# A change to a kernel

A Trainium2 kernel in Tile for eight cores. Each change is traced through the code before it is run; then its result is given, and at the end why.

## The reference

~~~python
import numpy as np
import jax
import jax.numpy as jnp
def _softmax(x, axis=-1):
    return jax.nn.softmax(x, axis=axis)
def _gelu(x):
    return jax.nn.gelu(x, approximate=True)
def _silu(x):
    return jax.nn.silu(x)
def _sigmoid(x):
    return jax.nn.sigmoid(x)
def _layernorm(x, axis=-1, eps=1e-05):
    m = jnp.mean(x, axis=axis, keepdims=True)
    v = jnp.var(x, axis=axis, keepdims=True)
    return (x - m) / jnp.sqrt(v + eps)
def _scatter_add(tgt, idx, src, axis=0):
    return tgt.at[idx].add(src)
def _segment_sum(src, seg, n):
    return jax.ops.segment_sum(src, seg, n)
kernel_name = 'mk_seq_postln_d1_jaxref_r4_1a40e1'
def setup_float32(seed: int=0):
    np.random.seed(seed)
    _w = jnp.asarray
    def _L0_attn_setup():
        import jax, jax.numpy as jnp
        import numpy as np
        import math
        B, N, E, D = (4, 2048, 256, 64)
        key = jax.random.key(0)
        kx, kq, kk, kv, ko = jax.random.split(key, 5)
        x = jax.random.normal(kx, (B, N, E), dtype=jnp.float32)
        wq = jnp.sign(jax.random.normal(kq, (D, E), dtype=jnp.float32)) / math.sqrt(E)
        wk = jnp.sign(jax.random.normal(kk, (D, E), dtype=jnp.float32)) / math.sqrt(E)
        wv = jnp.sign(jax.random.normal(kv, (D, E), dtype=jnp.float32)) / math.sqrt(E)
        wo = jnp.sign(jax.random.normal(ko, (E, D), dtype=jnp.float32)) / math.sqrt(D)
        return {'x': x, 'wq': wq, 'wk': wk, 'wv': wv, 'wo': wo}
    _L0_attn_in = _L0_attn_setup()
    def _L0_ffn_setup():
        import jax, jax.numpy as jnp
        import numpy as np
        D_IN, D_HID = (256, 1024)
        def _ternary(key, shape):
            return jax.random.randint(key, shape, -1, 2).astype(jnp.float32)
        def _tlin(x, w, s):
            return jnp.einsum('bsi,oi->bso', x, w) * s
        key = jax.random.key(0)
        ks = jax.random.split(key, 12)
        inv = lambda fan: 1.0 / np.sqrt(fan).astype(np.float32)
        return {'x': jax.random.normal(ks[0], (4, 512, D_IN), dtype=jnp.float32), 'w1_w': _ternary(ks[1], (D_HID, D_IN)), 'w1_s': jax.random.uniform(ks[2], (D_HID,), dtype=jnp.float32) * inv(D_IN), 'w2_w': _ternary(ks[3], (D_HID, D_IN)), 'w2_s': jax.random.uniform(ks[4], (D_HID,), dtype=jnp.float32) * inv(D_IN), 'h1_w': _ternary(ks[5], (D_HID, D_HID)), 'h1_s': jax.random.uniform(ks[6], (D_HID,), dtype=jnp.float32) * inv(D_HID), 'h2_w': _ternary(ks[7], (D_HID, D_HID)), 'h2_s': jax.random.uniform(ks[8], (D_HID,), dtype=jnp.float32) * inv(D_HID), 'w3_w': _ternary(ks[9], (D_IN, D_HID)), 'w3_s': jax.random.uniform(ks[10], (D_IN,), dtype=jnp.float32) * inv(D_HID)}
    _L0_ffn_in = _L0_ffn_setup()
    _d = {'L0_attn_x': _L0_attn_in['x'], 'L0_attn_wq': _L0_attn_in['wq'], 'L0_attn_wk': _L0_attn_in['wk'], 'L0_attn_wv': _L0_attn_in['wv'], 'L0_attn_wo': _L0_attn_in['wo'], 'L0_ffn_w1_w': _L0_ffn_in['w1_w'], 'L0_ffn_w1_s': _L0_ffn_in['w1_s'], 'L0_ffn_w2_w': _L0_ffn_in['w2_w'], 'L0_ffn_w2_s': _L0_ffn_in['w2_s'], 'L0_ffn_h1_w': _L0_ffn_in['h1_w'], 'L0_ffn_h1_s': _L0_ffn_in['h1_s'], 'L0_ffn_h2_w': _L0_ffn_in['h2_w'], 'L0_ffn_h2_s': _L0_ffn_in['h2_s'], 'L0_ffn_w3_w': _L0_ffn_in['w3_w'], 'L0_ffn_w3_s': _L0_ffn_in['w3_s']}
    _x0 = _d['L0_attn_x']
    _d['L0_attn_x'] = jax.random.normal(jax.random.fold_in(jax.random.key(0), 1), (1, 4096, 256), dtype=_x0.dtype)
    del _x0
    return _d
def reference_float32(L0_attn_x, L0_attn_wq, L0_attn_wk, L0_attn_wv, L0_attn_wo, L0_ffn_w1_w, L0_ffn_w1_s, L0_ffn_w2_w, L0_ffn_w2_s, L0_ffn_h1_w, L0_ffn_h1_s, L0_ffn_h2_w, L0_ffn_h2_s, L0_ffn_w3_w, L0_ffn_w3_s):
    def _L0_attn_ref(x, wq, wk, wv, wo):
        import jax, jax.numpy as jnp
        import numpy as np
        import math
        B, N, E, D = (4, 2048, 256, 64)
        Q = jnp.einsum('bne,de->bnd', x, wq)
        K = jnp.einsum('bne,de->bnd', x, wk)
        V = jnp.einsum('bne,de->bnd', x, wv)
        energy = jnp.einsum('bnd,bne->bde', K, V)
        context = jnp.einsum('bnd,bde->bne', Q, energy)
        context = context * jnp.asarray(math.sqrt(3.0 / D), dtype=context.dtype)
        out = jnp.einsum('bnd,ed->bne', context, wo)
        return out
    def _L0_ffn_ref(x, w1_w, w1_s, w2_w, w2_s, h1_w, h1_s, h2_w, h2_s, w3_w, w3_s):
        import jax, jax.numpy as jnp
        import numpy as np
        D_IN, D_HID = (256, 1024)
        def _ternary(key, shape):
            return jax.random.randint(key, shape, -1, 2).astype(jnp.float32)
        def _tlin(x, w, s):
            return jnp.einsum('bsi,oi->bso', x, w) * s
        h = jax.nn.silu(_tlin(x, w1_w, w1_s)) * _tlin(x, w2_w, w2_s)
        h = jax.nn.gelu(_tlin(h, h1_w, h1_s), approximate=False)
        h = jax.nn.gelu(_tlin(h, h2_w, h2_s), approximate=False)
        return _tlin(h, w3_w, w3_s)
    x = L0_attn_x
    x = _layernorm(x + _L0_attn_ref(x, L0_attn_wq, L0_attn_wk, L0_attn_wv, L0_attn_wo), axis=-1)
    x = _layernorm(x + _L0_ffn_ref(x, L0_ffn_w1_w, L0_ffn_w1_s, L0_ffn_w2_w, L0_ffn_w2_s, L0_ffn_h1_w, L0_ffn_h1_s, L0_ffn_h2_w, L0_ffn_h2_s, L0_ffn_w3_w, L0_ffn_w3_s), axis=-1)
    return x
_drawn_inputs = setup_float32
def setup_float32(seed=0):
    import zlib
    import numpy as np
    out = dict(_drawn_inputs(seed))
    spreads = {}
    factors = {'L0_ffn_w1_w': 8.0,
     'L0_ffn_w1_s': 8.0,
     'L0_ffn_w2_w': 8.0,
     'L0_ffn_w2_s': 8.0,
     'L0_ffn_h1_w': 8.0,
     'L0_ffn_h1_s': 8.0,
     'L0_ffn_h2_w': 8.0,
     'L0_ffn_h2_s': 8.0,
     'L0_ffn_w3_w': 8.0,
     'L0_ffn_w3_s': 8.0}
    for name, (base, spread) in spreads.items():
        noise = np.random.default_rng([zlib.crc32(name.encode()), seed]).standard_normal(out[name].shape)
        drawn = base * np.exp(spread * noise) if base else spread * noise
        out[name] = jnp.asarray(drawn.astype(out[name].dtype))
    for name, factor in factors.items():
        out[name] = (out[name] * factor).astype(out[name].dtype)
    return out
def setup_inputs():
    return {k: jnp.asarray(v).astype(jnp.bfloat16) for k, v in setup_float32(0).items()}
def reference(**inputs):
    out = reference_float32(**{k: v.astype(jnp.float32) for k, v in inputs.items()})
    return jax.tree.map(lambda v: v.astype(jnp.bfloat16), out)
~~~

## The kernel

This version passes the check below.

~~~python
import math
from contextlib import ExitStack
import concourse.bass as bass
from concourse import mybir
from concourse.libnrt import PhysicalAddress, get_dma_mask_from_physical, logical_to_physical_core_id
BF = mybir.dt.bfloat16
F32 = mybir.dt.float32
ACT = mybir.ActivationFunctionType
ALU = mybir.AluOpType
ENG = mybir.EngineType
ALL8 = ("core_a", "core_b", "hbm")
GROUPS = [list(range(8))]
EPS = 1e-5
PIECES = [(0, 2), (2, 1), (3, 1)]
PARTS = [(0, [1, 2, 3, 4, 5, 6, 7]), (1, [1, 2, 3, 4, 5, 6, 7]), (2, [1, 2, 3]), (2, [4, 5, 6, 7])]
def input_shard_spec():
    return {
        "L0_attn_x": (None, ALL8, None),
        "L0_ffn_w1_w": (ALL8, None),
        "L0_ffn_w2_w": (ALL8, None),
        "L0_ffn_h1_w": (ALL8, None),
        "L0_ffn_h2_w": (ALL8, None),
        "L0_ffn_w3_w": (None, ALL8),
    }
def kernel(tc, ins, outs):
    nc = tc.nc
    with ExitStack() as ctx:
        _body(ctx, tc, nc, ins, outs[0])
def _body(ctx, tc, nc, ins, out):
    sb = ctx.enter_context(tc.sbuf_pool(name="sb", bufs=1))
    hp = ctx.enter_context(tc.sbuf_pool(name="hp", bufs=3))
    ps = ctx.enter_context(tc.psum_pool(name="ps", bufs=1))
    banks = ps.tile([128, 8, 512], F32, name="banks")
    def bank(i, dt=F32):
        return banks[:, i, :] if dt == F32 else banks[:, i, :].bitcast(dt)
    def tile(name, shape, dt=BF):
        return sb.tile(shape, dt, name=name, tag=name)
    x_sb = tile("x_sb", [128, 4, 256])
    wkv = tile("wkv", [128, 256])
    wq = tile("wq", [64, 256])
    wo = tile("wo", [128, 2, 64])
    w12 = tile("w12", [128, 2, 256])
    h1n = tile("h1n", [128, 1024])
    h2n = tile("h2n", [128, 1024])
    w3n = tile("w3n", [128, 2, 128])
    sc_in = tile("sc_in", [34, 128])
    nc.sync.dma_start(out=x_sb[:], in_=ins["L0_attn_x"][0, :, :].rearrange("(p t) e -> p t e", t=4))
    nc.sync.dma_start(out=wkv[0:64, :], in_=ins["L0_attn_wk"][:, :])
    nc.sync.dma_start(out=wkv[64:128, :], in_=ins["L0_attn_wv"][:, :])
    nc.sync.dma_start(out=wq[:], in_=ins["L0_attn_wq"][:, :])
    nc.sync.dma_start(out=wo[:], in_=ins["L0_attn_wo"].rearrange("(c p) d -> p c d", p=128))
    nc.sync.dma_start(out=w12[:, 0], in_=ins["L0_ffn_w1_w"][:, :])
    nc.sync.dma_start(out=w12[:, 1], in_=ins["L0_ffn_w2_w"][:, :])
    nc.sync.dma_start(out=h1n[:], in_=ins["L0_ffn_h1_w"][:, :])
    for i, k in enumerate(["w1_s", "w2_s", "h1_s", "h2_s"]):
        nc.sync.dma_start(out=sc_in[i * 8 : i * 8 + 8, :], in_=ins["L0_ffn_" + k].rearrange("(m p) -> m p", p=128))
    nc.sync.dma_start(out=sc_in[32:34, :], in_=ins["L0_ffn_w3_s"].rearrange("(m p) -> m p", p=128))
    e_all = tile("e_all", [128, 256])
    w12_all = tile("w12_all", [128, 8, 512])
    h1_all = tile("h1_all", [128, 8, 1024])
    h2_all = tile("h2_all", [128, 8, 1024])
    w3_all = tile("w3_all", [128, 8, 256])
    fins = [tile(f"fin{i}", [128, len(ranks), PIECES[p][1] * 256]) for i, (p, ranks) in enumerate(PARTS)]
    shared = [e_all[:], w12_all[:], h1_all[:], h2_all[:], w3_all[:]] + [f[:] for f in fins]
    ctx.enter_context(tc.manual_schedule(engines={ENG.PE, ENG.DVE, ENG.Activation}))
    zero = tile("zero", [128, 512])
    nc.vector.memset(zero[:], 0.0)
    eps = tile("eps", [128, 1], F32)
    nc.vector.memset(eps[:], EPS)
    reps = tile("reps", [128, 1], F32)
    nc.vector.memset(reps[:], math.sqrt(EPS) / 16)
    mhalf = tile("mhalf", [128, 1], F32)
    nc.vector.memset(mhalf[:], -0.5)
    warm = tile("warm", [128, 1], F32)
    nc.scalar.activation(warm[:], eps[:], ACT.Sqrt)
    ident = tile("ident", [128, 128])
    nc.gpsimd.memset(ident[:], 0.0)
    nc.gpsimd.affine_select(out=ident[:], in_=ident[:], pattern=[[-1, 128]], compare_op=ALU.not_equal,
                            fill=1.0, base=0, channel_multiplier=1)
    cen = tile("cen", [128, 2, 256])
    nc.gpsimd.memset(cen[:], -1.0 / 256)
    for c in range(2):
        nc.gpsimd.affine_select(out=cen[:, c], in_=cen[:, c], pattern=[[-1, 256]], compare_op=ALU.not_equal,
                                fill=255.0 / 256, base=128 * c, channel_multiplier=1)
    sel = tile("sel", [64, 4, 8, 16])
    nc.gpsimd.tensor_copy(sel[:], ident[0:64, 0:64].rearrange("p (h o d) -> p h o d", h=4, o=1).to_broadcast([64, 4, 8, 16]))
    pid = nc.sync.partition_id()
    cc = ctx.enter_context(tc.collective(replica_groups=GROUPS, shared_outs=shared, sems=5 + len(PARTS)))
    def gather(sem, every, mine, repeat="R p f -> S p R f"):
        inc = cc.remote_dma_broadcast_einops(every[:], mine[:], remote_sem=sem, repeat=repeat)
        cc.wait_inc(sem, inc, acquire=[every[:]])
    def dummy(n, i):
        p = bank(i)
        for _ in range(n):
            nc.tensor.matmul(p, lhsT=zero[:, 0:128], rhs=zero[:], start=True, stop=True)
    dummy(5, 7)
    xT = tile("xT", [128, 2, 512])
    wkvT = tile("wkvT", [128, 2, 128])
    wqT = tile("wqT", [128, 2, 64])
    def x_transpose(t):
        p = bank(t, BF)
        for c in range(2):
            nc.tensor.transpose(p[:, c * 128 : (c + 1) * 128], x_sb[:, t, c * 128 : (c + 1) * 128], ident[:])
        copy = nc.vector.tensor_copy if t % 2 == 0 else nc.scalar.copy
        copy(xT[:, :, t * 128 : (t + 1) * 128], p[:, 0:256].rearrange("p (c r) -> p c r", c=2))
    x_transpose(0)
    x_transpose(1)
    p = bank(4, BF)
    for c in range(2):
        nc.tensor.transpose(p[:, c * 128 : (c + 1) * 128], wkv[:, c * 128 : (c + 1) * 128], ident[:])
    nc.vector.tensor_copy(wkvT[:], p[:, 0:256].rearrange("p (c k) -> p c k", c=2))
    x_transpose(2)
    x_transpose(3)
    p = bank(5, BF)
    for c in range(2):
        nc.tensor.transpose(p[:, c * 64 : (c + 1) * 64], wq[:, c * 128 : (c + 1) * 128], ident[0:64, 0:64])
    nc.scalar.copy(wqT[:], p[:, 0:128].rearrange("p (c k) -> p c k", c=2))
    kv = tile("kv", [128, 4, 128])
    def kv_rows(t, p):
        for c in range(2):
            nc.tensor.matmul(p, lhsT=xT[:, c, t * 128 : (t + 1) * 128], rhs=wkvT[:, c, :], start=(c == 0), stop=(c == 1))
    p = bank(6)
    kv_rows(0, p[:, 0:128])
    kv_rows(1, p[:, 128:256])
    nc.vector.tensor_copy(kv[:, 0:2], p[:, 0:256].rearrange("p (t k) -> p t k", t=2))
    p = bank(7)
    kv_rows(2, p[:, 0:128])
    nc.scalar.copy(kv[:, 2], p[:, 0:128])
    p = bank(4)
    kv_rows(3, p[:, 0:128])
    nc.scalar.copy(kv[:, 3], p[:, 0:128])
    e_ps = [bank(0), bank(1)]
    for i in range(2):
        nc.tensor.matmul(e_ps[i][0:16, 0:128], lhsT=zero[:, 0:16], rhs=zero[:, 0:128], start=True, stop=False)
    p = bank(5)
    wocT = tile("wocT", [64, 256])
    for c in range(2):
        nc.tensor.matmul(p[0:64, 0:256], lhsT=wo[:, c, :], rhs=cen[:, c, :], start=(c == 0), stop=(c == 1))
    nc.vector.tensor_scalar(wocT[:], p[0:64, 0:256], math.sqrt(3.0 / 64), None, ALU.mult)
    for t in range(4):
        for hi in range(4):
            nc.tensor.matmul(e_ps[hi // 2][0:16, hi % 2 * 64 : hi % 2 * 64 + 64], lhsT=kv[:, t, 64 + hi * 16 : 80 + hi * 16],
                             rhs=kv[:, t, 0:64], start=False, stop=(t == 3 and hi % 2 == 1))
    e_sb = tile("e_sb", [16, 256])
    nc.vector.tensor_copy(e_sb[:, 0:128], e_ps[0][0:16, 0:128])
    nc.scalar.copy(e_sb[:, 128:256], e_ps[1][0:16, 0:128])
    gather(cc.sems[0], e_all, e_sb, "R p f -> S (R p) f")
    p12 = bank(3, BF)
    for w in range(2):
        for c in range(2):
            j = w * 2 + c
            nc.tensor.transpose(p12[:, j * 128 : (j + 1) * 128], w12[:, w, c * 128 : (c + 1) * 128], ident[:])
    w12_mine = tile("w12_mine", [128, 512])
    nc.scalar.copy(w12_mine[:], p12[:, 0:512])
    gather(cc.sems[1], w12_all, w12_mine)
    woR = tile("woR", [128, 4, 256])
    for half in range(2):
        p = bank((2, 6)[half])
        for j in range(2):
            nc.tensor.matmul(p[:, j * 256 : (j + 1) * 256], lhsT=sel[:, half * 2 + j].rearrange("p r d -> p (r d)"),
                             rhs=wocT[:], start=True, stop=True)
        copy = nc.scalar.copy if half else nc.vector.tensor_copy
        copy(woR[:, half * 2 : half * 2 + 2], p.rearrange("p (h e) -> p h e", h=2))
    p = bank(7)
    for c in range(2):
        nc.tensor.matmul(p[0:64, :], lhsT=wqT[:, c, :], rhs=xT[:, c, :], start=(c == 0), stop=(c == 1))
    qT = tile("qT", [64, 512])
    nc.vector.tensor_copy(qT[:], p[0:64, :])
    nc.vector.memset(h2n[0:1, 0:1], 0.0)
    nc.vector.memset(w3n[0:1, 0, 0:1], 0.0)
    nc.sync.dma_start(out=h2n[:], in_=ins["L0_ffn_h2_w"][:, :])
    nc.sync.dma_start(out=w3n[:], in_=ins["L0_ffn_w3_w"].rearrange("(c p) k -> p c k", p=128))
    y_ps = [bank(i) for i in (4, 5, 2, 3)]
    def y_from_x(t):
        for c in range(2):
            nc.tensor.matmul(y_ps[t][:, 0:256], lhsT=xT[:, c, t * 128 : (t + 1) * 128], rhs=cen[:, c, :],
                             start=(c == 0), stop=False)
    y_from_x(0)
    y_from_x(1)
    b_ps = [bank(0), bank(1)]
    b_sb = tile("b_sb", [64, 256])
    for i in range(2):
        for hi in range(4):
            nc.tensor.matmul(b_ps[i][0:64, 0:128], lhsT=e_all[:, hi * 64 : (hi + 1) * 64],
                             rhs=woR[:, hi, i * 128 : (i + 1) * 128], start=(hi == 0), stop=(hi == 3))
    nc.vector.tensor_copy(b_sb[:, 0:128], b_ps[0][0:64, 0:128])
    nc.scalar.copy(b_sb[:, 128:256], b_ps[1][0:64, 0:128])
    y_from_x(2)
    y_from_x(3)
    for t in range(4):
        nc.tensor.matmul(y_ps[t][:, 0:256], lhsT=qT[:, t * 128 : (t + 1) * 128], rhs=b_sb[:], start=False, stop=True)
    h1_ps = bank(6, BF)
    for k in range(8):
        nc.tensor.transpose(h1_ps[:, k * 128 : (k + 1) * 128], h1n[:, k * 128 : (k + 1) * 128], ident[:])
    s_ps = bank(7, BF)
    nc.tensor.transpose(s_ps[:, 0:34], sc_in[:], ident[0:34, 0:34])
    x1T = tile("x1T", [128, 2, 512])
    x1 = tile("x1", [128, 4, 256])
    mv = tile("mv", [128, 4, 2], F32)
    sd = tile("sd", [128, 4], F32)
    rs = tile("rs", [128, 4], F32)
    scale = tile("scale", [128, 34], F32)
    def squares(t):
        junk = hp.tile([128, 256], BF, name="junk")
        nc.scalar.activation(junk[:], y_ps[t][:, 0:256], ACT.Square, scale=1.0 / 16, accum_out=mv[:, t, 1:2])
    def moments(t):
        st = hp.tile([128, 6], F32, name="st")
        nc.vector.bn_stats(st[:], y_ps[t][:, 0:256])
        nc.vector.bn_aggr(mv[:, t, :], st[:])
    def deviations(pair):
        a = pair * 2
        nc.scalar.activation(sd[:, a : a + 2], mv[:, a : a + 2, 1], ACT.Sqrt, bias=eps[:])
    def normalize(pair):
        a, b = pair * 2, pair * 2 + 1
        nc.vector.reciprocal(rs[:, a : b + 1], sd[:, a : b + 1])
        nc.vector.tensor_scalar(x1[:, b], y_ps[b][:, 0:256], rs[:, b : b + 1], None, ALU.mult)
        nc.scalar.mul(x1[:, a], y_ps[a][:, 0:256], rs[:, a : a + 1])
    x1_banks = [(0, 1), (4, 5)]
    def transposes(pair):
        for c in range(2):
            p = bank(x1_banks[pair][c], BF)
            for t in (pair * 2, pair * 2 + 1):
                o = t % 2 * 128
                nc.tensor.transpose(p[:, o : o + 128], x1[:, t, c * 128 : (c + 1) * 128], ident[:])
            copy = nc.scalar.copy if c else nc.vector.tensor_copy
            copy(x1T[:, c, pair * 256 : pair * 256 + 256], p[:, 0:256])
    squares(0)
    moments(1)
    squares(2)
    deviations(0)
    moments(3)
    deviations(1)
    normalize(0)
    normalize(1)
    nc.vector.tensor_copy(scale[:], s_ps[:, 0:34])
    transposes(0)
    transposes(1)
    h1_mine = tile("h1_mine", [128, 1024])
    nc.vector.tensor_copy(h1_mine[:], h1_ps)
    gather(cc.sems[2], h1_all, h1_mine)
    h = tile("h", [128, 8, 512])
    order = [2, 3, 7, 0, 1, 4]
    def up(half, m):
        rows = slice(half * 256, half * 256 + 256)
        p = bank(order[(half * 8 + m) % 6]).rearrange("p (w r) -> p w r", w=2)
        for w in range(2):
            for c in range(2):
                nc.tensor.matmul(p[:, w], lhsT=w12_all[:, m, (w * 2 + c) * 128 : (w * 2 + c + 1) * 128],
                                 rhs=x1T[:, c, rows], start=(c == 0), stop=(c == 1))
        s = hp.tile([128, 256], BF, name="silu")
        nc.scalar.activation(s[:], p[:, 0], ACT.Silu, scale=scale[:, m : m + 1])
        nc.vector.scalar_tensor_tensor(h[:, m, rows], p[:, 1], scale[:, 8 + m : 9 + m], s[:], ALU.mult, ALU.mult)
    for m in range(8):
        up(0, m)
    h2_ps = bank(5, BF)
    for k in range(8):
        nc.tensor.transpose(h2_ps[:, k * 128 : (k + 1) * 128], h2n[:, k * 128 : (k + 1) * 128], ident[:])
    h2_mine = tile("h2_mine", [128, 1024])
    for m in range(8):
        up(1, m)
        if m in (1, 4):
            o = (m // 4) * 512
            nc.vector.tensor_copy(h2_mine[:, o : o + 512], h2_ps[:, o : o + 512])
    gather(cc.sems[3], h2_all, h2_mine)
    g1 = tile("g1", [128, 8, 512])
    def mid(m):
        p = bank(m % 4)
        for k in range(8):
            nc.tensor.matmul(p, lhsT=h1_all[:, m, k * 128 : (k + 1) * 128], rhs=h[:, k], start=(k == 0), stop=(k == 7))
        nc.scalar.activation(g1[:, m], p, ACT.Gelu, scale=scale[:, 16 + m : 17 + m])
    mid(0)
    w3s = tile("w3s", [128, 2, 128])
    for c in range(2):
        nc.vector.tensor_scalar(w3s[:, c], w3n[:, c], scale[:, 32 + c : 33 + c], None, ALU.mult)
    p = bank(7)
    for c in range(2):
        nc.tensor.matmul(p[:, 0:256], lhsT=w3s[:, c, :], rhs=cen[:, c, :], start=(c == 0), stop=(c == 1))
    w3_mine = tile("w3_mine", [128, 256])
    nc.vector.tensor_copy(w3_mine[:], p[:, 0:256])
    gather(cc.sems[4], w3_all, w3_mine)
    for m in range(1, 8):
        mid(m)
    g2 = tile("g2", [128, 8, 512])
    o_sb = tile("o_sb", [128, 4, 256])
    fout = out[0].rearrange("(r p t) e -> p r t e", r=8, p=128)
    def low(piece, m):
        t0, n = PIECES[piece]
        rows = slice(t0 * 128, (t0 + n) * 128)
        p = bank(m % 4)
        for k in range(8):
            nc.tensor.matmul(p[:, 0 : n * 128], lhsT=h2_all[:, m, k * 128 : (k + 1) * 128], rhs=g1[:, k, rows],
                             start=(k == 0), stop=(k == 7))
        nc.scalar.activation(g2[:, m, rows], p[:, 0 : n * 128], ACT.Gelu, scale=scale[:, 24 + m : 25 + m])
    def down(t, last):
        cols = slice(t * 128, (t + 1) * 128)
        y, n = (banks[:, 4:6, 0:128], 128) if last else (banks[:, 6 + t % 2 : 7 + t % 2, 0:256], 256)
        parts = [(y[:, i], i * n) for i in range(256 // n)]
        for c in range(2):
            for p, o in parts:
                nc.tensor.matmul(p, lhsT=x1T[:, c, cols], rhs=cen[:, c, o : o + n], start=(c == 0), stop=False)
        for k in range(8):
            for p, o in parts:
                nc.tensor.matmul(p, lhsT=g2[:, k, cols], rhs=w3_all[:, k, o : o + n], start=False, stop=(k == 7))
        var = hp.tile([128, 2], F32, name="var")
        rstd = hp.tile([128, 1], F32, name="rstd")
        if last:
            junk = hp.tile([128, 2, 128], BF, name="junk2")
            nc.scalar.activation(junk[:], y, ACT.Square, scale=1.0 / 16, bias=reps[:], accum_out=var[:, 1:2])
        else:
            st = hp.tile([128, 6], F32, name="st")
            nc.vector.bn_stats(st[:], parts[0][0])
            nc.vector.bn_aggr(var[:], st[:])
            nc.vector.tensor_scalar(var[:, 1:2], var[:, 1:2], EPS, None, ALU.add)
        nc.gpsimd.tensor_tensor(rstd[:], var[:, 1:2], mhalf[:], ALU.pow)
        for i, (p, o) in enumerate(parts):
            dst = o_sb[:, t, o : o + n]
            if i == 0:
                nc.vector.tensor_scalar(dst, p, rstd[:], None, ALU.mult)
            else:
                nc.scalar.mul(dst, p, rstd[:])
    def send(piece):
        t0, n = PIECES[piece]
        mine = o_sb[:, t0 : t0 + n].rearrange("p t e -> p (t e)")
        nc.sync.dma_start(out=fout[:, 0, t0 : t0 + n, :], in_=o_sb[:, t0 : t0 + n, :], cond=(pid == 0))
        groups = [i for i, (p, _) in enumerate(PARTS) if p == piece]
        for arm in tc.SwitchCoreId([ENG.Pool], n=512):
            rank = arm.logical % 8
            for i in groups:
                ranks = PARTS[i][1]
                if rank == 0:
                    cc.wait_inc(cc.sems[5 + i], sum(_route(arm, r)[1] for r in ranks), acquire=[fins[i][:]])
                elif rank in ranks:
                    to, _, mask = _route(arm, rank)
                    cc.remote_dma(fins[i][:, rank - ranks[0], :], mine, remote_sem=cc.sems[5 + i], pid=to.pnc,
                                  routing_id=to.rid, dma_engine_mask=mask)
        for i in groups:
            ranks = PARTS[i][1]
            nc.sync.dma_start(out=fout[:, ranks[0] : ranks[-1] + 1, t0 : t0 + n, :],
                              in_=fins[i][:].rearrange("p r (t e) -> p r t e", e=256), cond=(pid == 0))
    last = len(PIECES) - 1
    for piece in range(last + 1):
        for m in range(8):
            low(piece, m)
            if m == 0 and piece:
                t0, n = PIECES[piece - 1]
                for t in range(t0, t0 + n):
                    down(t, False)
                send(piece - 1)
    t0, n = PIECES[last]
    for t in range(t0, t0 + n):
        down(t, True)
    send(last)
def _route(arm, rank):
    first = arm.logical - arm.logical % 8
    here = logical_to_physical_core_id(first + rank, arm.node_id_4, trn_type="TRN2")
    there = logical_to_physical_core_id(first, arm.node_id_4, trn_type="TRN2")
    mask = get_dma_mask_from_physical(here, there)
    return PhysicalAddress.from_phys(there, node_id=arm.node_id_4), bin(mask).count("1"), mask
~~~

## The check

Each version is built for the chip and then run in the instruction-level simulator with its race detector on. The run must end, and the outputs must be finite and agree with the reference within bounds. A version can fail by a data race, a semaphore race, a deadlock, NaN or inf, wrong values, a read of memory that it has not written, or a refusal by the build. The simulator fills memory that was never written with NaN and refuses most reads of bytes that still belong to an earlier tile. Tile gives a tile its slot at its first write; tiles of one tag take their slots in the order in which the code first writes them, while other ready work may be reordered; a deadlock over slots is found when the kernel is built.

## Change 1, to the kernel above

~~~diff
--- before.py
+++ after.py
@@ -47,8 +47,8 @@
     nc.sync.dma_start(out=x_sb[:], in_=ins["L0_attn_x"][0, :, :].rearrange("(p t) e -> p t e", t=4))
     nc.sync.dma_start(out=wkv[0:64, :], in_=ins["L0_attn_wk"][:, :])
     nc.sync.dma_start(out=wkv[64:128, :], in_=ins["L0_attn_wv"][:, :])
+    nc.sync.dma_start(out=wo[:], in_=ins["L0_attn_wo"].rearrange("(c p) d -> p c d", p=128))
     nc.sync.dma_start(out=wq[:], in_=ins["L0_attn_wq"][:, :])
-    nc.sync.dma_start(out=wo[:], in_=ins["L0_attn_wo"].rearrange("(c p) d -> p c d", p=128))
     nc.sync.dma_start(out=w12[:, 0], in_=ins["L0_ffn_w1_w"][:, :])
     nc.sync.dma_start(out=w12[:, 1], in_=ins["L0_ffn_w2_w"][:, :])
     nc.sync.dma_start(out=h1n[:], in_=ins["L0_ffn_h1_w"][:, :])
@@ -82,8 +82,9 @@
     for c in range(2):
         nc.gpsimd.affine_select(out=cen[:, c], in_=cen[:, c], pattern=[[-1, 256]], compare_op=ALU.not_equal,
                                 fill=255.0 / 256, base=128 * c, channel_multiplier=1)
-    sel = tile("sel", [64, 4, 8, 16])
-    nc.gpsimd.tensor_copy(sel[:], ident[0:64, 0:64].rearrange("p (h o d) -> p h o d", h=4, o=1).to_broadcast([64, 4, 8, 16]))
+    wo_rep = tile("wo_rep", [128, 2, 4, 8, 16])
+    for c in range(2):
+        nc.gpsimd.tensor_copy(wo_rep[:, c], wo[:, c, :].rearrange("p (h o d) -> p h o d", h=4, o=1).to_broadcast([128, 4, 8, 16]))
     pid = nc.sync.partition_id()
     cc = ctx.enter_context(tc.collective(replica_groups=GROUPS, shared_outs=shared, sems=5 + len(PARTS)))
     def gather(sem, every, mine, repeat="R p f -> S p R f"):
@@ -111,10 +112,6 @@
     nc.vector.tensor_copy(wkvT[:], p[:, 0:256].rearrange("p (c k) -> p c k", c=2))
     x_transpose(2)
     x_transpose(3)
-    p = bank(5, BF)
-    for c in range(2):
-        nc.tensor.transpose(p[:, c * 64 : (c + 1) * 64], wq[:, c * 128 : (c + 1) * 128], ident[0:64, 0:64])
-    nc.scalar.copy(wqT[:], p[:, 0:128].rearrange("p (c k) -> p c k", c=2))
     kv = tile("kv", [128, 4, 128])
     def kv_rows(t, p):
         for c in range(2):
@@ -129,14 +126,13 @@
     p = bank(4)
     kv_rows(3, p[:, 0:128])
     nc.scalar.copy(kv[:, 3], p[:, 0:128])
+    p = bank(5, BF)
+    for c in range(2):
+        nc.tensor.transpose(p[:, c * 64 : (c + 1) * 64], wq[:, c * 128 : (c + 1) * 128], ident[0:64, 0:64])
+    nc.scalar.copy(wqT[:], p[:, 0:128].rearrange("p (c k) -> p c k", c=2))
     e_ps = [bank(0), bank(1)]
     for i in range(2):
         nc.tensor.matmul(e_ps[i][0:16, 0:128], lhsT=zero[:, 0:16], rhs=zero[:, 0:128], start=True, stop=False)
-    p = bank(5)
-    wocT = tile("wocT", [64, 256])
-    for c in range(2):
-        nc.tensor.matmul(p[0:64, 0:256], lhsT=wo[:, c, :], rhs=cen[:, c, :], start=(c == 0), stop=(c == 1))
-    nc.vector.tensor_scalar(wocT[:], p[0:64, 0:256], math.sqrt(3.0 / 64), None, ALU.mult)
     for t in range(4):
         for hi in range(4):
             nc.tensor.matmul(e_ps[hi // 2][0:16, hi % 2 * 64 : hi % 2 * 64 + 64], lhsT=kv[:, t, 64 + hi * 16 : 80 + hi * 16],
@@ -157,10 +153,14 @@
     for half in range(2):
         p = bank((2, 6)[half])
         for j in range(2):
-            nc.tensor.matmul(p[:, j * 256 : (j + 1) * 256], lhsT=sel[:, half * 2 + j].rearrange("p r d -> p (r d)"),
-                             rhs=wocT[:], start=True, stop=True)
-        copy = nc.scalar.copy if half else nc.vector.tensor_copy
-        copy(woR[:, half * 2 : half * 2 + 2], p.rearrange("p (h e) -> p h e", h=2))
+            for c in range(2):
+                nc.tensor.matmul(p[:, j * 256 : (j + 1) * 256], lhsT=wo_rep[:, c, half * 2 + j].rearrange("p r d -> p (r d)"),
+                                 rhs=cen[:, c, :], start=(c == 0), stop=(c == 1))
+        dst, src = woR[:, half * 2 : half * 2 + 2], p.rearrange("p (h e) -> p h e", h=2)
+        if half == 0:
+            nc.vector.tensor_scalar(dst, src, math.sqrt(3.0 / 64), None, ALU.mult)
+        else:
+            nc.scalar.mul(dst, src, math.sqrt(3.0 / 64))
     p = bank(7)
     for c in range(2):
         nc.tensor.matmul(p[0:64, :], lhsT=wqT[:, c, :], rhs=xT[:, c, :], start=(c == 0), stop=(c == 1))
@@ -176,7 +176,6 @@
             nc.tensor.matmul(y_ps[t][:, 0:256], lhsT=xT[:, c, t * 128 : (t + 1) * 128], rhs=cen[:, c, :],
                              start=(c == 0), stop=False)
     y_from_x(0)
-    y_from_x(1)
     b_ps = [bank(0), bank(1)]
     b_sb = tile("b_sb", [64, 256])
     for i in range(2):
@@ -185,15 +184,21 @@
                              rhs=woR[:, hi, i * 128 : (i + 1) * 128], start=(hi == 0), stop=(hi == 3))
     nc.vector.tensor_copy(b_sb[:, 0:128], b_ps[0][0:64, 0:128])
     nc.scalar.copy(b_sb[:, 128:256], b_ps[1][0:64, 0:128])
+    def y_from_attention(t):
+        nc.tensor.matmul(y_ps[t][:, 0:256], lhsT=qT[:, t * 128 : (t + 1) * 128], rhs=b_sb[:], start=False, stop=True)
+    y_from_x(1)
     y_from_x(2)
+    y_from_attention(0)
+    y_from_attention(1)
     y_from_x(3)
-    for t in range(4):
-        nc.tensor.matmul(y_ps[t][:, 0:256], lhsT=qT[:, t * 128 : (t + 1) * 128], rhs=b_sb[:], start=False, stop=True)
+    y_from_attention(2)
+    y_from_attention(3)
     h1_ps = bank(6, BF)
     for k in range(8):
         nc.tensor.transpose(h1_ps[:, k * 128 : (k + 1) * 128], h1n[:, k * 128 : (k + 1) * 128], ident[:])
     s_ps = bank(7, BF)
     nc.tensor.transpose(s_ps[:, 0:34], sc_in[:], ident[0:34, 0:34])
+    dummy(3, 0)
     x1T = tile("x1T", [128, 2, 512])
     x1 = tile("x1", [128, 4, 256])
     mv = tile("mv", [128, 4, 2], F32)
@@ -224,47 +229,52 @@
                 nc.tensor.transpose(p[:, o : o + 128], x1[:, t, c * 128 : (c + 1) * 128], ident[:])
             copy = nc.scalar.copy if c else nc.vector.tensor_copy
             copy(x1T[:, c, pair * 256 : pair * 256 + 256], p[:, 0:256])
-    squares(0)
-    moments(1)
-    squares(2)
-    deviations(0)
-    moments(3)
-    deviations(1)
-    normalize(0)
-    normalize(1)
-    nc.vector.tensor_copy(scale[:], s_ps[:, 0:34])
-    transposes(0)
-    transposes(1)
-    h1_mine = tile("h1_mine", [128, 1024])
-    nc.vector.tensor_copy(h1_mine[:], h1_ps)
-    gather(cc.sems[2], h1_all, h1_mine)
     h = tile("h", [128, 8, 512])
-    order = [2, 3, 7, 0, 1, 4]
-    def up(half, m):
-        rows = slice(half * 256, half * 256 + 256)
-        p = bank(order[(half * 8 + m) % 6]).rearrange("p (w r) -> p w r", w=2)
+    up_banks = [2, 3, 7, 0, 1, 4]
+    def up_matmuls(half, m):
+        p = bank(up_banks[(half * 8 + m) % 6]).rearrange("p (w r) -> p w r", w=2)
         for w in range(2):
             for c in range(2):
                 nc.tensor.matmul(p[:, w], lhsT=w12_all[:, m, (w * 2 + c) * 128 : (w * 2 + c + 1) * 128],
-                                 rhs=x1T[:, c, rows], start=(c == 0), stop=(c == 1))
+                                 rhs=x1T[:, c, half * 256 : half * 256 + 256], start=(c == 0), stop=(c == 1))
+        return p
+    def up_gate(half, m, p):
         s = hp.tile([128, 256], BF, name="silu")
         nc.scalar.activation(s[:], p[:, 0], ACT.Silu, scale=scale[:, m : m + 1])
-        nc.vector.scalar_tensor_tensor(h[:, m, rows], p[:, 1], scale[:, 8 + m : 9 + m], s[:], ALU.mult, ALU.mult)
-    for m in range(8):
-        up(0, m)
+        nc.vector.scalar_tensor_tensor(h[:, m, half * 256 : half * 256 + 256], p[:, 1], scale[:, 8 + m : 9 + m], s[:],
+                                       ALU.mult, ALU.mult)
+    h1_mine = tile("h1_mine", [128, 1024])
+    squares(0)
+    squares(1)
+    deviations(0)
+    moments(2)
+    normalize(0)
+    moments(3)
+    deviations(1)
+    nc.vector.tensor_copy(h1_mine[:, 0:512], h1_ps[:, 0:512])
+    transposes(0)
+    p0 = up_matmuls(0, 0)
+    normalize(1)
+    nc.vector.tensor_copy(h1_mine[:, 512:1024], h1_ps[:, 512:1024])
+    gather(cc.sems[2], h1_all, h1_mine)
+    nc.vector.tensor_copy(scale[:], s_ps[:, 0:34])
+    transposes(1)
+    up_gate(0, 0, p0)
+    for m in range(1, 8):
+        up_gate(0, m, up_matmuls(0, m))
     h2_ps = bank(5, BF)
     for k in range(8):
         nc.tensor.transpose(h2_ps[:, k * 128 : (k + 1) * 128], h2n[:, k * 128 : (k + 1) * 128], ident[:])
     h2_mine = tile("h2_mine", [128, 1024])
     for m in range(8):
-        up(1, m)
+        up_gate(1, m, up_matmuls(1, m))
         if m in (1, 4):
             o = (m // 4) * 512
             nc.vector.tensor_copy(h2_mine[:, o : o + 512], h2_ps[:, o : o + 512])
     gather(cc.sems[3], h2_all, h2_mine)
     g1 = tile("g1", [128, 8, 512])
     def mid(m):
-        p = bank(m % 4)
+        p = bank((1, 2, 3, 0)[m % 4])
         for k in range(8):
             nc.tensor.matmul(p, lhsT=h1_all[:, m, k * 128 : (k + 1) * 128], rhs=h[:, k], start=(k == 0), stop=(k == 7))
         nc.scalar.activation(g1[:, m], p, ACT.Gelu, scale=scale[:, 16 + m : 17 + m])
~~~

### Trace

1. The hunks, in the diff's order.
 - The load of `wo` moves ahead of `wq`.
 - `sel` goes away. `wo_rep` [128, 2, 4, 8, 16] BF is filled from `wo` by two gpsimd copies.
 - The `wq` transposes (bank 5) move after `kv_rows(3)`. `wocT` and its bank 5 matmuls go.
 - `woR` is built in banks 2 and 6 from `wo_rep` and `cen`, two matmuls per region. The scale is applied on evacuation.
 - `y_from_x(1)` moves after the `b_sb` copies. `y_from_attention` is interleaved with `y_from_x` on banks 4, 5, 2, 3.
 - `dummy(3, 0)` is added on bank 0.
 - `up` splits into `up_matmuls` and `up_gate`. The layernorm sequence is reordered, and `h1_mine` is copied in halves.
 - `mid` uses banks 1, 2, 3, 0.

2. Are the gpsimd copies legal, and are their inputs written? `wo[:, c, :]` is [128, 64], viewed as h=4, o=1, d=16 and broadcast to [128, 4, 8, 16]. That matches `wo_rep[:, c]`. Both sides are SBUF. `wo` is written by its DMA under the same name before the copy in code order, and Tile makes the wait. `wo_rep` costs 2·4·8·16·2 = 2048 bytes per partition, against 1024 for `sel` and 512 for `wocT` removed, so growth is 512 bytes.

3. Does `woR` keep its meaning? Before, row (r, d) of head group hi was row hi·16+d of √(3/64)·woᵀ·cen, selected by `sel`. Now `lhsT=wo_rep[:, c, hi]` has columns (r, d) holding `wo[:, c, hi*16+d]`, and c = 0, 1 sums both halves of the rows with `cen[:, c]`. `tensor_scalar` and `nc.scalar.mul` both apply √(3/64). The result is the same apart from one rounding fewer. Within bank 2, j=0 finishes both of its matmuls before j=1 uses `start=True`, so clearing the bank's written bits harms no open sum. The Trainium skill's PSUM page warns of that only for groups open together.

4. Bank 5: `wqT` now comes from bank 5 after `kv_rows(3)`. Its next writer is `y_from_x(1)`, later in code than `nc.scalar.copy(wqT[:], ...)`. The reader of `wqT` is the bank 7 matmul for `qT`, also later. With `wocT` gone, nothing else stands in bank 5 between them.

5. The y groups: `y_from_x(0)` opens bank 4, then 1 opens bank 5 and 2 opens bank 2. `y_from_attention(0)` and `(1)` close banks 4 and 5. `y_from_x(3)` opens bank 3, and attention closes 2 and 3. Each group has its own bank. Bank 2's earlier content went to `woR[:, 0:2]`, and bank 3's `p12` went to `w12_mine`; both copies precede in code. All four sums get x and attention terms.

6. `dummy(3, 0)` overwrites bank 0. The last value there was `b_ps[0]`, copied to `b_sb[:, 0:128]` before. The next use is `transposes(0)` with c=0, which writes columns 0:256 before reading them. No value is lost.

7. Statistics: `squares(1)` replaces `moments(1)`, writing `mv[:, 1, 1:2]`, the only field `deviations(0)` reads of tile 1. Rows of y are centred by `cen` and the centred `woR`, so the mean square equals the variance. `moments(2)` and `moments(3)` write `mv[:, 2]` and `mv[:, 3]` before `deviations(1)`. `junk` and `st` rotate over three slots with short uses.

8. Bank walk through the reordered sequence, with `y_ps = [bank(i) for i in (4, 5, 2, 3)]`:
 - `squares(0)` and `squares(1)` read banks 4 and 5; `moments(2)` reads bank 2.
 - `normalize(0)` reads banks 5 and 4 into `x1[:, 1]` and `x1[:, 0]`.
 - `moments(3)` reads bank 3; `deviations(1)` reads no bank, only `mv` and `eps`.
 - `transposes(0)` writes banks 0 and 1, and fills `x1T[:, :, 0:256]`.
 - `p0 = up_matmuls(0, 0)` takes `up_banks[(0*8+0) % 6]` = `up_banks[0]` = 2.
 - `normalize(1)` then runs with a=2, b=3 and reads `y_ps[3]` (bank 3) and `y_ps[2]` (bank 2).

9. Does `up_matmuls(0, 0)` truly destroy `y_ps[2]`? It writes `p[:, w]` for w = 0, 1, that is columns 0:256 and 256:512 of bank 2, on all 128 partitions, with `start=(c == 0)`. The first matmul of each w overwrites. `y_ps[2][:, 0:256]` is exactly the w=0 region. Afterwards `nc.scalar.mul(x1[:, a], y_ps[a][:, 0:256], rs[:, a : a + 1])` with a=2 reads it. Nothing copied the unnormalized tile 2 elsewhere; `moments(2)` kept only its statistics.

10. Could tracing order rescue it? Dependencies follow code order over the tile's accesses: the matmul is a write, the later `scalar.mul` a read after that write. Tile therefore makes the read wait for the overwrite, and PE, DVE and Activation are under `manual_schedule`. The access is ordered, so there is no race or bank collision, and the wrong bytes are read every time. Previously both `normalize` calls preceded every `up`, so bank 2 was free.

11. What does the wrong tile do? `x1[:, 2]` becomes the w1 product of hidden block 0 with rows 0:256, times `rs[:, 2]`. These are finite values, written by real matmuls. `transposes(1)` carries them into `x1T[:, :, 256:384]`; `down(2)` uses them as residual, and `up_matmuls(1, m)` as ffn input. Token tile t=2 on each core, a quarter of the output rows, is unrelated to the reference. Magnitudes grow perhaps a hundredfold in x1, far inside the fp32/bf16 range, and the last layernorm rescales them.

12. Is there a cycle? `up_matmuls(0, 0)` needs `x1T` half 0 and `w12_all`. `normalize(1)` waits on it, and it waits on nothing of `normalize(1)`. `up_gate(0, 0, p0)` reads bank 2 after that, and bank 2 is next written at flat index 6, behind this gate. No cycle appears.

13. Remaining places. `h1_mine` halves 0:512 and 512:1024 cover the tile before `gather(cc.sems[2], ...)`. `scale` is copied from bank 7 before `up_gate(0, 0)`, and bank 7 is rewritten by up index 2, later. `transposes(1)` writes banks 4 and 5 after both were read. In `mid`, the last ups (indices 10 to 15) use 1, 4, 2, 3, 7, 0, and their gates precede in code; banks 1, 2, 3, 0 are reused with readers before them. The w3 matmul takes bank 7 after index 14's gate. All of these hold.

14. Weighing: the one fault is the reuse of bank 2 by `up_matmuls(0, 0)` ahead of `normalize(1)`. It is certain on every schedule, ordered, and finite. The forecast is a run that ends with finite outputs that miss the reference in the rows of tile 2.

Verdict before the run: it gives wrong values (chance of passing: 3 in 100).

### Result

The version gave wrong values.

~~~text
AssertionError: relative error 4.810287e-01 > 2e-2
assert 0.4810287338271952 < 0.02
~~~

## Trying a fix

Step 9 names the fault: `up_matmuls(0, 0)` overwrites bank 2 before `normalize(1)` reads `y_ps[2]`. The corrupted tile 2 accounts for the relative error 0.481 against the limit 2e-2. Bank 0 is already free there, so rotating `up_banks` keeps the early matmuls.

~~~diff
--- before.py
+++ after.py
@@ -231,5 +231,5 @@
             copy(x1T[:, c, pair * 256 : pair * 256 + 256], p[:, 0:256])
     h = tile("h", [128, 8, 512])
-    up_banks = [2, 3, 7, 0, 1, 4]
+    up_banks = [0, 2, 3, 7, 1, 4]
     def up_matmuls(half, m):
         p = bank(up_banks[(half * 8 + m) % 6]).rearrange("p (w r) -> p w r", w=2)
~~~

Flat index 0 now takes bank 0, whose transposes are copied into `x1T`, which the matmuls need anyway. `transposes(1)` uses banks 4 and 5, so `p0` survives until its gate. Banks 2, 3 and 7 come at indices 1 to 3, after `normalize(1)` and the `scale` copy. Indices 10 to 15 take 1, 4, 0, 2, 3, 7, all gated before `mid` or `w3` reuses them. No space is added; a second numeric fault behind the first is the small remaining risk. Chance of passing: 94 in 100.

The patched version passed the check.

The run confirms that rotating `up_banks` cures the fault: the patched version passes and was not run on a chip. `p0` still precedes `normalize(1)`, and nothing in the change is given up. Which rows had been wrong remains unshown by either run. Another place to mend would be the order of calls, with `p0` below `normalize(1)`, but `p0` would then wait for the read of bank 2 there.

## Why change 1 failed

The rule comes from the code: bytes of a bank may be rewritten only when every read of their earlier value stands above the write. Tile orders the accesses but keeps no copy of the value. The Trainium skill's PSUM page confirms that a `first_mm` matmul overwrites its outputs.

Before the change both `normalize` calls preceded every `up`, so bank 2 was free. A chip would compute the same wrong tile (not run).

The trace in hindsight. The forecast before the change's run held. Steps 8 and 9 decided it.

Step 11 has one false estimate: "Magnitudes grow perhaps a hundredfold in x1". The w1 product is roughly 100 (256 terms, ternary weights times 8), but the code multiplies it by `rs[:, 2]`, and the attention sum makes y itself of the order of a hundred or more. So `x1[:, 2]` stays near one or below. The conclusion of finite values stands.

Step 3's "apart from one rounding fewer" is also false, though harmless. The old `sel` matmul only picked bf16 rows of `wocT` by ones and zeros, so its second bf16 write was exact. Old and new `woR` are each rounded once, after the scale.

In the patched version bank 0 is safe for `p0`: its earlier readers, the `b_sb` and `x1T` copies among them, come first, and `transposes(1)` in banks 4 and 5 leaves it intact until `up_gate(0, 0, p0)`.

To carry over. When a matmul is hoisted above an evacuation in a hand-managed set of PSUM banks, look up the bank its rotation gives on the first trip. Check that every reader of the earlier contents of the bytes it writes stands above it, and that no other write to those bytes, apart from the matmuls of its own group, stands between it and its own reader.
